# A change to a kernel

A Trainium2 kernel in raw Bass. Each change is traced through the code before it is run; then its result is given, and at the end why.

## The inputs

The reference program's inputs, by name, type and shape:

~~~text
x: float32 [3125, 256]
src: int32 [53125]
dst: int32 [53125]
edge_type_16: int32 [53125]
L0_gnn_Wf: float32 [16, 256, 256]
L0_gnn_Wb: float32 [16, 256, 256]
L0_gnn_loop_weight: float32 [256, 256]
L0_gnn_forward_bias: float32 [256]
L0_gnn_backward_bias: float32 [256]
L0_gnn_self_bias: float32 [256]
L0_mix_ln1_w: float32 [256]
L0_mix_ln1_b: float32 [256]
L0_mix_Wx: float32 [256, 256]
L0_mix_bx: float32 [256]
L0_mix_Wq: float32 [32, 32]
L0_mix_Wk: float32 [32, 32]
L0_mix_Wv: float32 [32, 32]
L0_mix_Wo: float32 [256, 256]
L0_mix_bo: float32 [256]
L0_mix_ln2_w: float32 [256]
L0_mix_ln2_b: float32 [256]
L0_mix_W1: float32 [1024, 256]
L0_mix_b1: float32 [1024]
L0_mix_W2: float32 [256, 1024]
L0_mix_b2: float32 [256]
L0_ffn_Wr: float32 [256, 8]
L0_ffn_br: float32 [8]
L0_ffn_ln_g: float32 [8, 256]
L0_ffn_ln_b: float32 [8, 256]
L0_ffn_W1: float32 [8, 256, 1024]
L0_ffn_b1: float32 [8, 1024]
L0_ffn_W2: float32 [8, 1024, 256]
L0_ffn_b2: float32 [8, 256]
~~~

## The kernel

This version passes the check below. Parts that the changes do not touch are left out, as marked.

~~~python
import concourse.bass as bass
from concourse import mybir
N, C, E, R = 3125, 256, 53125, 16
P = 128
NT = 25
NP = NT * P
EC = 416
KC, CW = 13, 32
QB, QW = 2, 16
NQ, QK, HW = EC // 8, CW // 8, 8
NG = EC // QW
GK = NT * KC
# ... lines 13 to 15 left out
NX, TOPK = 8, 2
AUX = 12 + C
TE = (P * EC + NT * (P - 1)) // P
TX = (N * TOPK + NX * (P - 1)) // P
# ... lines 20 to 28 stand in the diff
C_ROW = C_TOK + NT
C_N = C_ROW + 1
# ... lines 31 to 46 left out
def half_constants(np):
    row = np.concatenate([np.repeat(np.arange(LT), QB), np.repeat(np.arange(P), QB), np.arange(TE)])
    return np.broadcast_to(row.astype(np.float16), (P, H_N))
class Engine:
    def __init__(self, e, ns, sem):
        self.e, self.ns, self.sem, self.n = e, ns, sem, 0
    def wait(self, sem, value):
        if value > 0:
            self.e.wait_ge(sem, value)
    def link(self, ins):
        ins.then_inc(self.sem, 1)
        self.n += 1
        self.e.wait_ge(self.sem, self.n)
    def mark(self, ins):
        ins.then_inc(self.sem, 1)
        self.n += 1
    def join(self):
        self.e.wait_ge(self.sem, self.n)
    def barrier(self, sem, n, parties=4):
        self.e.drain().then_inc(sem, 1)
        self.e.wait_ge(sem, parties * n)
# ... lines 68 to 70 left out
def build(nc, a, out):
    from contextlib import ExitStack
    ctx = ExitStack()
    ds = bass.ds
# ... lines 75 to 80 left out
    with ctx:
        def sb(name, cols, dt=f32, rows=P):
            return ctx.enter_context(nc.sbuf_tensor(name, [rows, cols], dt))
        nsem = [0]
        scope = []
        def sem(name, whole=False):
            nsem[0] += 1
            s_ = nc.alloc_semaphore(f"{name}_{nsem[0]}")
            if not whole:
                scope.append(s_)
            return s_
        def sems(name, n, whole=False):
            return [sem(f"{name}{i}", whole) for i in range(n)]
        def end_of_block():
# ... lines 95 to 102 stand in the diff
        small = sb("small", 860)
        ps = [ctx.enter_context(nc.psum_tensor(f"bank{i}", [P, 512], f32)) for i in range(8)]
# ... lines 105 to 107 left out
        def ar(off, n, rows=P):
            return arena[0:rows, off:off + n]
# ... lines 110 to 121 left out
        til, base, incl, gst = (sm(NT) for _ in range(4))
# ... lines 123 to 126 left out
        brow = sb("brow", 512, bf16, 96)
        rows_o = sb("rows_o", C, bf16, 96)
        rows_2 = sb("rows_2", C, bf16, 96)
        row_sel = sb("row_sel", P, bf16, 96)
        lw = sb("lw", 512)
        kmax = sb("kmax", C)
        Pm = sb("Pm", 512)
        gmap_b = sb("gmap_bwd", TE, i32, 64)
        s_v, s_a = sem("dve", True), sem("act", True)
# ... lines 136 to 139 left out
        S = Engine(None, nc.sync, None)
        vec, act, pe = nc.vector, nc.scalar, nc.tensor
# ... lines 142 to 145 left out
        def tile_stats(src, t):
            V.mark(vec.bn_stats(st[:, ds(t * 6, 6)], src[:, ds(t * C, C)]))
# ... lines 148 to 170 left out
        def first_norm(a0, a1, i):
# ... lines 172 to 177 left out
            V.mark(vec.tensor_tensor(d, me, mo, ALU.subtract))
# ... lines 179 to 201 left out
        def norm_apply(dst, t, src, m, r):
            return vec.tensor_scalar(dst, src[:, ds(t * C, C)], m[:, ds(t, 1)], r[:, ds(t, 1)],
                                     ALU.subtract, ALU.mult)
        def three_parts(rows, raw, part):
            for j in range(3):
# ... lines 207 to 210 left out
                if j < 2:
                    V.link(vec.tensor_tensor(raw, raw, part, ALU.subtract))
        L0 = 0
        F0 = 1248
        ACCF, IDXF = 880, 7305
        WM0 = IDXF + 2 * TE
# ... lines 217 to 226 stand in the diff
        sorts = (so_f, so_b)
        ei = [ar(L0 + j * EC, EC).bitcast(i32) for j in range(3)]
# ... lines 229 to 231 left out
        key16, so_f.place, so_f.ltile = (ar(h + 208 * j, 208).bitcast(f16) for j in range(3))
        so_f.vAB = ar(h + 624, 416).bitcast(f16)
        h += 1040
        so_f.hcst = ar(h, H_N // 2).bitcast(f16)
        h += H_N // 2
        so_f.eqL = ar(h, LT * QW // 2).bitcast(f16)
        h += LT * QW // 2
        AB0 = h
        so_f.AB = [ar(AB0 + j * LT * QW, LT * QW).bitcast(f16) for j in range(2)]
        h += 2 * LT * QW
        tile_ge = ar(h, TE, NT)
        so_f.G16 = [ar(h + j * TE // 2, TE // 2, LT).bitcast(f16) for j in range(2)]
        h += TE
        so_f.S16 = [ar(R2 + 8192 + j * TE // 2, TE // 2, LT).bitcast(f16) for j in range(2)]
        so_f.L1C = [ar(h + 2 * LT * j, 2 * LT) for j in range(2)]
        h += 4 * LT
        so_f.FT = [ar(h + P * j, P, LT).bitcast(f16) for j in range(2)]
        h += 2 * P
        assert h <= IDXF and ACCF >= 2 * TE and ACCF + NT * (C + 1) <= IDXF, h
        assert R2 + 8192 <= 32768, R2 + 8192
        so_f.ohP = [work[:, 1024 + 1024 * j:2048 + 1024 * j].bitcast(f16) for j in range(2)]
        so_f.w, so_f.acc = QW, (1, 2)
        h = R1 + 8192
        so_b.place, so_b.ltile = (ar(h + 208 * j, 208).bitcast(f16) for j in range(2))
        so_b.vAB = ar(h + 416, 416).bitcast(f16)
        h += 832
        so_b.hcst = ar(h, H_N // 2).bitcast(f16)
        h += H_N // 2
        so_b.G16 = [ar(h + j * TE // 2, TE // 2, LT).bitcast(f16) for j in range(2)]
        h += TE
        so_b.L1C = [ar(h + 2 * LT * j, 2 * LT) for j in range(2)]
        h += 4 * LT
        assert h <= R1 + NT * EC, h
        h = SPARE
        so_b.FT = [ar(h + P * j, P, LT).bitcast(f16) for j in range(2)]
        h += 2 * P
        so_b.eqL = ar(h, LT * HW // 2).bitcast(f16)
        h += LT * HW // 2
        so_b.AB = [ar(h + j * LT * HW, LT * HW).bitcast(f16) for j in range(2)]
# ... lines 271 to 277 stand in the diff
            x.iotaL, x.iotaP, x.iotaT = half_views(x.hcst)
        hit = ar(R1, NT * EC // 2).bitcast(f16)
# ... lines 280 to 288 left out
        placei = [work[32:33, 512:512 + TE].bitcast(i32), gmap_b[32:33, :]]
        code, neg, row_f = work[:, 1024:1232].bitcast(f16), work[:, 1232:1232 + EC], work[:, 1648:1648 + EC]
        BD, BDk, BDv = (ar(AB0 + j * P, P) for j in range(3))
        WX, WOT = ar(AB0 + 384, 512), ar(AB0 + 896, 512)
        wp1, rp1, hp1 = (ar(AB0 + 1408 + j * 2 * NT, 2 * NT).rearrange("p (v t) -> p v t", v=2) for j in range(3))
# ... lines 294 to 304 stand in the diff
        s_r1f = sem("hits_done")
        s_l1i, s_l1, s_l1c, s_l1t, s_ft, s_gk, s_l2, s_post = (sem(n) for n in
            ("onehots_in", "chunk_mm", "chunk_out", "chunk_T", "chunk_T_out", "tile_onehot", "slots_mm",
             "slots_out"))
        def edge_values(d):
            key, other = (ei[1], ei[0]) if d == 0 else (ei[0], ei[1])
            V.link(vec.tensor_single_scalar(tmp_i, key, P - 1, op=ALU.bitwise_and))
            V.link(ts(so_f.vAB[:, EC:2 * EC], tmp_i, 1.0, ALU.add))
# ... lines 313 to 315 left out
            V.link(vec.tensor_copy(so_f.vAB[:, 0:EC], tmp_h))
# ... lines 317 to 324 left out
        def edge_counts(d):
# ... lines 326 to 328 left out
            V.link(vec.tensor_tensor(ct[:, 1:GK], sr[:, 1:GK], sr[:, 0:GK - 1], ALU.subtract))
            vec.tensor_tensor(sr, sr, ct, ALU.subtract).then_inc(s_cnt, 1)
# ... lines 331 to 335 left out
        def edge_places(d):
# ... lines 337 to 339 left out
            V.link(vec.tensor_tensor(off, Ss, Tt, ALU.subtract))
# ... lines 341 to 368 left out
            while n > 1:
                lo, m = (n + 1) // 2, n // 2
# ... lines 371 to 397 left out
            ts(gmapi[d], ps[3][0:1, 0:TE], float(NT - 1), ALU.min, float(W), ALU.mult).then_inc(s_gmr, 1)
# ... lines 399 to 442 left out
        SLOTS = 8 * NT
        COUNT, FIRST = [38, 118], 69
        def halves(s):
            lo, hi = ((x - FIRST) * 3 // 2 for x in (s, s + 1))
# ... lines 447 to 518 left out
        def chunk_out(d, k, bank):
# ... lines 520 to 522 left out
            act.activation(sorts[d].L1C[kk % 2], ps[bank][:, 0:2 * LT], ACT.Copy).then_inc(s_l1c, 1)
        def chunk_T_out(d, k, bank):
# ... lines 525 to 527 left out
            act.activation(sorts[d].FT[kk % 2], ps[bank][0:LT, 0:2 * P], ACT.Copy).then_inc(s_ft, 1)
# ... lines 529 to 540 left out
        zk = [work[:, 1024 + j * W:1024 + (j + 1) * W] for j in range(3)]
# ... lines 542 to 544 left out
        s_xn, s_tp, s_xT, s_pj, s_po, s_lp, s_la = (sem(n) for n in
            ("xn_ready", "transposed", "transposes_out", "proj_mm", "proj_out", "loop_mm", "loop_added"))
        s_td = sems("table_dma", 4)
        s_xk, s_xl, s_xr = sems("xT_kept", 2), sems("xT_again", 2), sems("xT_for_loop", 2)
        s_var, s_root = sem("var"), sem("root")
        def evacuate(s):
# ... lines 551 to 553 left out
            act.activation(ar(STG0 + s % 8 * 512, 512), ps[4 + s % 2][:, :], ACT.Copy).then_inc(s_po, 1)
# ... lines 555 to 562 left out
        def store_banks(d, t, h):
            s = 8 * (d * NT + t) + 2 * h + 2
            S.e.wait_ge(s_po, s)
            S.e.dma_start(tv[d][ds(t * P, P), h * 1024:(h + 1) * 1024],
# ... lines 567 to 577 left out
        def loop_xT(t):
            S.e.wait_ge(s_pj, 2 * SLOTS)
            S.wait(s_lp, t - 1)
# ... lines 581 to 593 stand in the diff
        def gather(e, m):
            d, j = divmod(m, EC)
            if GS <= j < RING:
                G.wait(s_sm, d * TE + j - GS + 1)
            elif m >= RING:
# ... lines 599 to 605 stand in the diff
            vec.tensor_tensor(oh_all[:, b:b + 4, :], iota.unsqueeze(1).broadcast_to(four),
                              loc[n // TE][:, c:c + 4].unsqueeze(2).broadcast_to(four),
                              ALU.is_equal).then_inc(s_oh, 1)
        def sum_tile(e, n):
# ... lines 610 to 612 left out
            if j < EC:
                m = d * EC + j
                e.wait_ge(s_ga[m % GS], 16 * (m // GS + 1))
            if n % 4 == 0:
                e.wait_ge(s_oh, n // 4 + 1)
            if n == WIDE:
# ... lines 619 to 626 stand in the diff
            for n in range(lo, hi):
                sum_tile(e, n)
        column, place = {}, {}
        def load_places(n):
            t = n % TE
            _, at = nc.values_load_multi_w_load_instructions(
# ... lines 633 to 638 stand in the diff
                gmapi[n // TE][0:1, t:t + 4], engines=(vec.engine,), min_val=0, max_val=(NT - 1) * W,
                skip_runtime_bounds_check_because="edge_places clamps the tile to NT - 1 before it multiplies by W")
            column.update((n + i, v) for i, v in enumerate(at))
        def add_sums(e, lo, hi):
            for n in range(lo, hi):
# ... lines 644 to 646 left out
                e.wait_ge(s_sm, n + 1)
                V.wait(s_ac, n)
                to = acc[d][:, ds(column.pop(n), W)]
                vec.tensor_tensor(to, to, ps[sum_bank(n)][:, 0:W], ALU.add).then_inc(s_ac, 1)
                if n % 4 == 1 and n + 3 < 2 * TE:
                    load_columns(n + 3)
                if n % 4 == 3 and n + OHS - 3 < 2 * TE:
# ... lines 654 to 660 stand in the diff
        latest, user = {}, []
        for n_ in range(2 * TE):
            user.append(latest.get(sum_bank(n_)))
            latest[sum_bank(n_)] = n_
        M1E, KME, M2E, MCE, M3E, M4E = (TE + n for n in (111, 123, 162, 169, 215, 220))
        def rows_upto(t):
            return TE - LEFT + 8 * t if t <= 3 else TE + (M1E - TE) * (t - 3) // (NT - 3)
# ... lines 668 to 674 left out
            return M4E + fed * min(k, paced) // paced + DRIFT * max(0, min(k - paced, 12)) // 12
        def mlp_upto(i):
# ... lines 677 to 683 stand in the diff
        qin = [ar(TMP + 1024 + C * j, C) for j in range(4)]
        qT = [ar(TMP + 2048 + C * j, C) for j in range(2)]
# ... lines 686 to 688 left out
        assert TMP + 3072 <= R1 + NT * EC - 512
        W1T_off, W2T_off = STG0, STG0 + 2048
        z2 = [Pm[:, j * C:(j + 1) * C] for j in range(2)]
        s_z, s_zt, s_zT, s_kq, s_kqc, s_kmx, s_q, s_qe, s_mrow = (sem(n) for n in
            ("z_row", "z_transposed", "zT", "kq_mm", "kq_out", "kmax", "q_minus_max", "q_exp", "kq_row"))
        s_mdma = sems("kq_dma", 3)
        s_xp, s_xv, s_xa = (sem(n) for n in ("mixer_products", "mixer_vectors", "mixer_copies"))
# ... lines 696 to 698 left out
        s_ki, s_qi = sems("k_in", 4), sems("q_in", 4)
        s_ks, s_ke, s_km = (sem(n) for n in ("k_minus_max", "k_exp", "kz_mm"))
        s_qt, s_qc, s_at, s_h = sem("q_transposed"), sem("qT"), sem("attn_mm"), sem("h_out")
        TURNS = (NT + 1) // 2
        EARLY = 22
        s_nm, s_z2, s_z2t, s_zc, s_m1, s_gl, s_m2, s_ad, s_bi, s_w1 = (sem(n) for n in
            ("minus_mean", "z2", "z2_transposed", "z2T", "mlp1", "gelu", "mlp2", "mlp_added", "bias_in",
             "mlp_weights"))
        def in_fours(eng, step, after=None, job=None):
# ... lines 708 to 716 left out
        def bin_positions(key, cols, bins, pos, sets, s_cnt, s_tot, bank):
            c_, t_, l_, b_, i_, end = (x[:, 0:bins] for x in (cnt, tot, til, base, incl, ends))
            views = []
            for g0, g1, hit, run in sets:
# ... lines 721 to 724 left out
                V.link(vec.tensor_tensor(h3, key.unsqueeze(1).broadcast_to(shape),
                                         iota[:, g0:g1].unsqueeze(2).broadcast_to(shape), ALU.is_equal))
# ... lines 727 to 729 left out
                V.link(vec.tensor_tensor(c_[:, g0 + 1:g1], end[:, g0 + 1:g1], end[:, g0:g1 - 1], ALU.subtract))
# ... lines 731 to 739 left out
            V.link(vec.tensor_tensor(b_, i_, l_, ALU.subtract))
            V.link(ts(b_, b_, float(P), ALU.mult, -1.0, ALU.add))
            V.link(vec.tensor_tensor(b_, b_, bank[:, 0:bins], ALU.add))
            for n, (g0, g1, h3, r3) in enumerate(views):
                V.link(vec.tensor_tensor(b_[:, g0 + 1:g1], b_[:, g0 + 1:g1], end[:, g0:g1 - 1], ALU.subtract))
                V.link(vec.tensor_tensor(r3, r3, b_[:, g0:g1].unsqueeze(2).broadcast_to([P, g1 - g0, cols]),
# ... lines 746 to 757 left out
        wr, br = sm(2 * NX), sm(NX)
        wgt = sm(2 * NT)
        key52, pos52, place52, tile52 = (sm(2 * NT) for _ in range(4))
# ... lines 761 to 769 left out
        s_cs = sem("router_sums")
# ... lines 771 to 781 left out
        PG = 10
        ohr = ar(8192, 2 * NT * P)
        ohq = [xn[:, j * 2 * NT * TX:(j + 1) * 2 * NT * TX].rearrange("p (t v q) -> p t v q", v=2, q=TX)
               for j in range(2)]
# ... lines 786 to 792 stand in the diff
            ("token_T", "token_T_out", "logits", "token_rows", "out_rows"))
        s_c5, s_t5, s_d, s_dw = sem("counts"), sem("totals"), sem("difference"), sem("ratio")
        s_o5, s_q5, s_m5, s_sl = (sem(n) for n in ("place_onehots", "tile_onehots", "slot_mm", "slots"))
# ... lines 796 to 802 left out
        s_w1x = sems("expert_weights", 4)
        s_g7, s_a7 = sems("token_gather", 4), sems("expert_rows", AR)
        s_t7, s_x7, s_h7, s_c7, s_y7, s_o7, s_sc = (sem(n) for n in
# ... lines 806 to 814 left out
        with nc.Block() as block:
            @block.gpsimd
            def _(e):
                G.e = e
                e.wait_ge(s_gmr, 2)
# ... lines 820 to 825 stand in the diff
                for m in range(EC):
                    gather(e, m)
# ... lines 828 to 833 left out
                for i, t in enumerate(SHARED):
                    xt = X1[:, ds(t * C, C)]
# ... lines 836 to 870 left out
            def _(e):
                S.e = e
                e.dma_start(cst[:, :], a["cst"]).then_inc(ld, 16)
                for j in range(4):
                    for c in range(2):
                        e.dma_start(ar(R2 + c * 4096 + j * 1024, 1024),
                                    a["Wf"][c * P:(c + 1) * P, j * 1024:(j + 1) * 1024]).then_inc(ldw[j], 16)
                for j, (a0, a1) in enumerate(XG[1:]):
                    e.dma_start(X1[:, a0 * C:a1 * C].rearrange("p (t c) -> p t c", c=C),
                                a["x"][a0 * P:a1 * P, :].rearrange("(t p) c -> p t c", p=P)).then_inc(ldx[1 + j], 16)
# ... lines 881 to 887 stand in the diff
                        load_xT(NT)
                    for h in range(4):
                        store_banks(0, t, h)
                    if t == 2:
# ... lines 892 to 902 stand in the diff
                    if t + 1 < NT:
                        load_xT(NT + t + 1)
                    for h in range(4):
                        store_banks(1, t, h)
                for j in range(2):
# ... lines 908 to 913 stand in the diff
                    e.dma_start(ar(W1T_off + c * HID, HID), a["mW1T"][c * P:(c + 1) * P, :]).then_inc(s_w1, 16)
                for j in range(8):
                    e.dma_start(ar(W2T_off + j * C, C), a["mW2T"][j * P:(j + 1) * P, :]).then_inc(s_w1, 16)
                for j, k in enumerate(("fwd_b", "bwd_b")):
                    e.dma_start(rb[j], a[k].broadcast_to([P, C])).then_inc(s_bi, 16)
                for t in range(NT):
# ... lines 920 to 922 left out
                    e.dma_start(mixd[ds(t * P, P), :], kq[t % 3]).then_inc(s_mdma[t % 3], 16)
                    if t == 20:
                        for x in range(4):
                            e.wait_ge(s_mdma[x % 3], 16 * (x // 3 + 1))
                            e.dma_start(kin[x], mixd[ds(x * P, P), 0:C]).then_inc(s_ki[x], 16)
                for j in range(3):
                    e.wait_ge(s_mdma[j], 16 * len(range(j, NT, 3)))
                for t in range(4, NT):
                    S.wait(s_km, t - 3)
                    e.dma_start(kin[t % 4], mixd[ds(t * P, P), 0:C]).then_inc(s_ki[t % 4], 16)
                for t in range(NT):
                    S.wait(s_qt, t - 3)
                    e.dma_start(qin[t % 4], mixd[ds(t * P, P), C:2 * C]).then_inc(s_qi[t % 4], 16)
                e.wait_ge(s_w1, 160)
                e.wait_ge(s_bi, 32)
                e.wait_ge(s_ac, 2 * TE)
# ... lines 939 to 942 left out
                def output(x0, x1):
                    e.dma_start(ar(WE2 + x0 * 2048, (x1 - x0) * 2048).rearrange("p (x f) -> p x f", f=2048),
                                w2[:, x0:x1, :]).then_inc(s_wx, 16)
# ... lines 946 to 952 left out
                for t in range(0, NT, 5):
                    e.dma_start(out[t * P:(t + 5) * P, :].rearrange("(t p) c -> p t c", p=P),
                                X1[:, t * C:(t + 5) * C].rearrange("p (t c) -> p t c", c=C)).then_inc(s_od, 16)
                e.dma_start(out[NP:NP + P, :], X1[:, 0:C]).then_inc(s_od, 16)
                e.wait_ge(s_sl, 1)
                for u in range(UNITS):
                    x = e.value_load(gxi[0:1, first(u):first(u) + 1], min_val=0, max_val=NX - 1)
# ... lines 960 to 965 left out
                    e.dma_start(aux[u % AR].rearrange("p (x c) -> p x c", x=1), rows_x[:, ds(x, 1), :]).then_inc(
                        s_a7[u % AR], 16)
                    e.dma_start(w1b[u % 4].rearrange("p (x k h) -> p x k h", x=1, k=2),
                                w1[:, ds(x, 1), :, :]).then_inc(s_w1x[u % 4], 16)
                for j in range(4):
                    e.wait_ge(s_w1x[j], 16 * len(range(j, UNITS, 4)))
# ... lines 972 to 978 stand in the diff
                for m in (BD, BDk, BDv):
                    vec.memset(m, 0.0).then_inc(zbd, 1)
                e.wait_ge(ldx[0], 16)
                for t in range(*XG[0]):
                    tile_stats(X1, t)
                first_norm(0, 5, 1)
                for t in range(*XG[0]):
                    norm_apply(xn[:, ds(t * C, C)], t, X1, mean, rp1[:, 0, :]).then_inc(s_xn, 1)
                for j in range(1, 3):
                    e.wait_ge(ldx[j], 16)
                    for t in range(*XG[j]):
                        tile_stats(X1, t)
                first_norm(5, NT, 2)
# ... lines 992 to 1002 stand in the diff
                V.mark(vec.tensor_copy(Pm[:, :], ps[6][:, :]))
# ... lines 1004 to 1009 left out
                edge_places(0)
# ... lines 1011 to 1017 left out
                edge_places(1)
                V.mark(vec.memset(kmax[:, :], -3.0e38))
                e.wait_ge(s_pj, SLOTS)
                for n in range(0, OHS, 4):
# ... lines 1022 to 1028 stand in the diff
                    if s == SORTED:
# ... lines 1030 to 1039 stand in the diff
                    e.wait_ge(s_qe, t + 1)
                    V.link(vec.tensor_reduce(rsum, qv, AX.X, ALU.add))
                    V.link(vec.reciprocal(rsum, rsum))
                    vec.tensor_tensor(qv, qv, rsum.unsqueeze(2).broadcast_to([P, HEADS, HD]),
                                      ALU.mult).then_inc(s_mrow, 1)
                for t in range(NT):
# ... lines 1046 to 1051 left out
                    vec.tensor_tensor(qv, qv, rmax.unsqueeze(2).broadcast_to([P, HEADS, HD]),
                                      ALU.subtract).then_inc(s_q, 1)
                    if t == 3:
                        e.wait_ge(s_zb, 1)
# ... lines 1056 to 1069 left out
                def k_less(t):
                    e.wait_ge(s_ki[t % 4], 16 * (t // 4 + 1))
                    vec.tensor_tensor(kin[t % 4], kin[t % 4], kmb, ALU.subtract).then_inc(s_ks, 1)
# ... lines 1073 to 1082 left out
                for c in range(2):
                    V.link(vec.reciprocal(den[:, c:c + 1], ps[4 + c][:, C:W]))
# ... lines 1085 to 1127 left out
                e.wait_ge(s_ac, TE)
                e.wait_ge(s_la, NT)
                degrees(0)
                for i in range(TURNS):
# ... lines 1132 to 1138 left out
                    vec.tensor_tensor(pair, pair, xn[:, ds(i * 2 * C, nu * C)], ALU.add).then_inc(s_ad, 1)
                e.wait_ge(s_ac, 2 * TE)
# ... lines 1141 to 1143 left out
                def token_stats():
# ... lines 1145 to 1148 left out
                    V.link(vec.tensor_tensor(td, me, mo, ALU.subtract))
# ... lines 1150 to 1155 left out
                    V.link(vec.tensor_tensor(l23, spread(mean), csum.unsqueeze(1).broadcast_to([P, NT, NX]),
# ... lines 1157 to 1165 left out
                io = iota[:, 0:NX].unsqueeze(1).broadcast_to([P, NT, NX])
                def spread(v):
                    return v.unsqueeze(2).broadcast_to([P, NT, NX])
# ... lines 1169 to 1172 left out
                def bias_rows(t):
                    xt = X1[:, ds(t * C, C)]
                    V.mark(vec.scalar_tensor_tensor(xt, rb[1], whas[:, ds(t, 1)], xt, ALU.mult, ALU.add))
                bias_rows(0)
                for t in range(NT):
                    xt = X1[:, ds(t * C, C)]
# ... lines 1179 to 1182 left out
                    vec.scalar_tensor_tensor(xt, acc[1][:, ds(t * W, C)], winv[:, ds(t, 1)], xt,
# ... lines 1184 to 1186 left out
                    if t > 0:
                        e.wait_ge(s_xs, t)
                        tile_stats(X1, t - 1)
                e.wait_ge(s_xs, NT)
# ... lines 1191 to 1197 stand in the diff
                V.link(vec.tensor_tensor(lg3, lg3, br.unsqueeze(1).broadcast_to([P, NT, NX]), ALU.add))
                def first_max(src, top, idx):
# ... lines 1200 to 1207 left out
                vec.tensor_tensor(v2, v2, v1, ALU.subtract).then_inc(s_d, 1)
                vd2 = vd.unsqueeze(1).broadcast_to([P, 2, NT])
# ... lines 1210 to 1232 left out
                V.link(vec.tensor_tensor(even, til[:, 0:NX], odd, ALU.subtract))
                V.mark(vec.tensor_tensor_scan(pe_, even, even, 0.0, ALU.add, ALU.max))
                V.link(vec.tensor_tensor_scan(od_, odd, odd, 0.0, ALU.add, ALU.max))
                V.link(vec.scalar_tensor_tensor(sq_, od_, pe_[:, NX - 1:NX], odd, ALU.add, ALU.subtract))
                V.mark(ts(even, odd, -1000.0, ALU.mult, 1000.0, ALU.add))
                V.link(vec.tensor_tensor(ce_, ends_, sq_, ALU.subtract))
                V.mark(vec.tensor_tensor(pe_, pe_, even, ALU.add))
                V.link(ts(ce_, ce_, od_[:, NX - 1:NX], ALU.subtract, 1.0, ALU.subtract))
                V.link(vec.tensor_tensor(ce_, ce_, odd, ALU.mult))
                slots_ = cst[:, C_TILE:C_TILE + TX].unsqueeze(1).broadcast_to([P, NX, TX])
                def per_expert(x):
                    return x.unsqueeze(2).broadcast_to([P, NX, TX])
# ... lines 1245 to 1257 left out
                for j, c0, c1 in PIECES:
                    hit_, tok_ = ohq[j][:, c0:c1, 1, :], ohq[j][:, c0:c1, 0, :]
                    shape = [P, c1 - c0, TX]
                    lo, hi = j * NT + c0, j * NT + c1
# ... lines 1262 to 1297 left out
            def _(e):
                A.e = e
                e.dma_start(X1[:, 0:5 * C].rearrange("p (t c) -> p t c", c=C),
                            a["x"][0:5 * P, :].rearrange("(t p) c -> p t c", p=P)).then_inc(ldx[0], 16)
                first_root(0, 5, 1)
                def fold_load(j):
                    if j < 6:
                        o, i = ((lncol[:, 0:2], a["ln1w"]), (lncol[:, 2:4], a["ln1b"]), (lncol[:, 4:6], a["ln2w"]),
                                (lncol[:, 6:8], a["ln2b"]), (b1col, a["mb1"]), (bxcol, a["bx"]))[j]
                        e.dma_start(o, i).then_inc(ldf, 16)
                    elif j < 12:
# ... lines 1309 to 1311 left out
                        e.dma_start(o, i[cs, :]).then_inc(ldf, 16)
                    elif j < 24:
                        m, k = ((BD, "WqT"), (BDk, "WkT"), (BDv, "Wv"))[j % 3]
                        o = slice((j - 12) // 3 * HD, (j - 12) // 3 * HD + HD)
                        if j == 12:
                            e.wait_ge(zbd, 3)
                        e.dma_start(m[o, o], a[k]).then_inc(ldf, 16)
# ... lines 1319 to 1325 stand in the diff
                    act.activation(xT[n % 2], ps[0][:, 0:C], ACT.Copy).then_inc(s_xT, 1)
                transposes_out(0)
                for s in range(SLOTS):
# ... lines 1329 to 1335 left out
                    if s % 8 == 4 and s // 8 + 1 < NT:
                        transposes_out(s // 8 + 1)
# ... lines 1338 to 1343 stand in the diff
                                   scale=rstd2[:, ds(t, 1)]).then_inc(s_z, 1)
                def z_out(t):
# ... lines 1346 to 1358 left out
                def zeros(t):
                    for c in range(2500 * t, min(2500 * t + 2500, NT * W), 833):
                        n = min(833, NT * W - c, 2500 * t + 2500 - c)
                        A.mark(act.activation(acc[1][:, c:c + n], cst[:, 0:n], ACT.Copy, scale=0.0))
                    if t == 2:
                        A.join()
                        e.sem_inc(s_zb, 1)
                for t in range(NT):
# ... lines 1367 to 1370 left out
                    act.activation(kq[t % 3], ps[4 + t % 2][:, :], ACT.Copy).then_inc(s_kqc, 1)
# ... lines 1372 to 1392 left out
                act.activation(M, ps[4][:, :], ACT.Copy).then_inc(s_xa, 1)
                for t in range(NT):
                    e.wait_ge(s_qt, t + 1)
                    A.wait(s_at, t - 1)
                    act.activation(qT[t % 2], ps[t % 2][:, 0:C], ACT.Copy).then_inc(s_qc, 1)
                    if t == EARLY + 1:
                        late_root(0, EARLY, 3)
                def normalise_pair(i):
# ... lines 1401 to 1403 left out
                    for u in range(width(i)):
                        t = i * 2 + u
                        act.activation(z2[u], xn[:, ds(t * C, C)], ACT.Identity, scale=rstd[:, ds(t, 1)],
                                       bias=mean[:, ds(t, 1)]).then_inc(s_z2, 1)
# ... lines 1408 to 1428 left out
                def token_T_out(t):
                    e.wait_ge(s_xt, t + 1)
                    A.wait(s_lg, t - 3)
                    act.activation(xkT[t % 4], ps[4 + t % 4][:, 0:C], ACT.Copy).then_inc(s_xc, 1)
# ... lines 1433 to 1435 left out
                for i, t in enumerate(SHARED):
# ... lines 1437 to 1445 left out
                for t in range(NT):
                    act.activation(xn[:, ds(t * C, C)], X1[:, ds(t * C, C)], ACT.Identity, scale=rp[:, 1, t:t + 1],
# ... lines 1448 to 1457 left out
                for g in range(2 * NT // PG):
# ... lines 1459 to 1461 left out
                    oh = ohr[:, g * PG * P:(g + 1) * PG * P]
                    act.activation(oh, oh, ACT.Relu, scale=-1.0, bias=ones[:, 0:1]).then_inc(s_o5, 1)
# ... lines 1464 to 1473 left out
            def _(e):
# ... lines 1475 to 1481 stand in the diff
                                pe.matmul(ps[1 + i][:, m * C + c * P:m * C + (c + 1) * P],
                                          WX[:, c * C + i * P:c * C + (i + 1) * P], bd, start=True, stop=True)
                    for m, bd in enumerate((BDk, BD)):
                        for c in range(2):
                            pe.matmul(ps[3][0:96, m * C + c * P:m * C + (c + 1) * P],
                                      bxcol[:, c:c + 1].broadcast_to([P, 96]), bd, start=True, stop=True)
# ... lines 1488 to 1500 left out
                for s in range(SLOTS):
                    if s % 8 == 0:
                        e.wait_ge(s_xT, s // 8 + 1)
                    if s < 8 and s % 2 == 0:
                        e.wait_ge(ldw[s // 2], 32)
# ... lines 1506 to 1510 left out
                    sort_counts(e, s)
# ... lines 1512 to 1521 stand in the diff
                    if c == 0:
                        e.wait_ge(s_xl[(NT + t) % 2], 16 * (t // 2 + 1))
                    project(1, SLOTS + s)
                    late_sort_mm(e, s)
                    sums(e, forward_upto(s), forward_upto(s + 1))
# ... lines 1527 to 1541 left out
                e.wait_ge(s_po, 2 * SLOTS)
# ... lines 1543 to 1659 left out
                def token_transpose(t):
                    e.wait_ge(s_xs, t + 1)
                    T.wait(s_xc, t - 3)
                    for k in range(2):
# ... lines 1664 to 1670 stand in the diff
                last.then_inc(s_cs, 1)
                e.wait_ge(s_ac, 2 * TE)
                token_transpose(0)
                for t in range(NT):
# ... lines 1675 to 1677 left out
                    for k in range(2):
                        last = pe.matmul(ps[0][:, t * NX:(t + 1) * NX], xkT[t % 4][:, k * P:(k + 1) * P],
                                         wr[:, k * NX:(k + 1) * NX], start=(k == 0), stop=(k == 1))
# ... lines 1681 to 1691 left out
                e.wait_ge(s_wx, 2 * 16)
                def x_transpose(u):
                    T.wait(s_x7, 2 * u)
                    for i, t in enumerate(tiles(u)):
# ... lines 1696 to 1710 left out
                def layer2(u):
                    x = e.value_load(gxi[0:1, first(u):first(u) + 1], min_val=0, max_val=NX - 1)
                    for i, t in enumerate(tiles(u)):
                        T.wait(s_o7, t - 1)
                        for j in range(8):
                            e.wait_ge(s_c7, 8 * u + j + 1)
                            h = hT7[u % 2][:, j * C + i * P:j * C + (i + 1) * P]
                            last = pe.matmul(ps[5 + t % 2][:, 0:C], h, arena[:, ds(x * 2048 + (WE2 + j * C), C)],
# ... lines 1719 to 1765 left out
~~~

## The check

Each version is built for the chip and then run in the instruction-level simulator with its race detector on. The run must end, and the outputs must be finite and agree with the reference within bounds. A version can fail by a data race, a semaphore race, a deadlock, NaN or inf, wrong values, a read of memory that it has not written, or a refusal by the build. The simulator fills memory that was never written with NaN and refuses most reads of bytes that still belong to an earlier tile. The race detector takes semaphore waits and drains, with what follows from them, as order. Queue order serves between TensorE's matmuls and transposes, except in the row-tile case below; on another engine it does not order a compute instruction's write after an earlier compute instruction's read, whatever the distance. It also counts as data races, when nothing orders them, two engines on one PSUM bank and 32-partition quadrant, reads included; two matmuls from different row tiles of one tiling mode into one bank and quadrant; and two Pool instructions in which different Q7 cores both read or both write the same 16 partitions, the cores being counted from each operand's start partition. A wait on an engine's compute instruction covers its earlier compute instructions. Most reads of SBUF or PSUM bytes last written under another tensor's name are refused, padding included.

## Change 1, to the kernel above

~~~diff
--- before.py
+++ after.py
@@ -20,9 +20,12 @@
 PAIRS = (-(-N * TOPK // P) - NX + 1) // 2
 UNITS = PAIRS + TX - 2 * PAIRS
 EPS = 1e-5
+ARENA, OHS = 34780, 8
+HB, XL, XT = 6, 12 * C + 244, 12
 HALF = 1563
 f32, i32, i16, bf16, f16 = (mybir.dt.float32, mybir.dt.int32, mybir.dt.int16, mybir.dt.bfloat16,
                             mybir.dt.float16)
+f32r = mybir.dt.float32r
 ALU, ACT, AX = mybir.AluOpType, mybir.ActivationFunctionType, mybir.AxisListType
 C_ID, C_IOTA, C_TRI, C_ONE, C_VALID = 0, 128, 256, 384, 512
 C_TILE, C_PID, C_TOK = C_VALID + NT, C_VALID + NT + TE, C_VALID + NT + TE + 1
@@ -95,8 +98,11 @@
             nc.clear_and_free_semaphores(list(scope))
             scope.clear()
             nc.all_engine_barrier()
-        arena = sb("arena", 36232)
+        arena = sb("arena", ARENA)
+        with nc.sbuf_tensor("x_lead", [P, XL], f32), nc.sbuf_tensor("halves", [P, HB * (2 * C + 2)], f32r) as half_t:
+            pass
         X1 = sb("X1", NT * C)
+        onehot = sb("onehot", OHS * P, f32r)
         xn = sb("xn", NT * C)
         cst = sb("cst", C_N)
         work = sb("work", 3074)
@@ -217,10 +223,10 @@
         STG0 = WM0 + 1536
         R1 = STG0 + 4096
         R2 = R1 + NT * EC
-        RING, OHS, GS = 32, 8, 16
+        RING, GS = 32, 16
         W = C + 1
         DRIFT = NT - 1
-        SPARE = R2 + RING * W + OHS * P
+        SPARE = R2 + RING * W
         class Sort:
             pass
         so_f, so_b = Sort(), Sort()
@@ -271,7 +277,7 @@
         h += 2 * LT * HW
         so_b.S16 = [ar(h + j * TE // 2, TE // 2, LT).bitcast(f16) for j in range(2)]
         h += TE
-        assert h <= SPARE + 2320 <= 36232, h
+        assert h <= SPARE + 2320 <= ARENA, h
         so_b.ohP = [work[:, 1024 + 512 * j:1536 + 512 * j].bitcast(f16) for j in range(2)]
         so_b.w, so_b.acc = HW, (2, 3)
         for x in sorts:
@@ -294,11 +300,11 @@
         raw_rows = work[0:96, 1024:2304]
         part_rows = work[0:96, 2304:2944].bitcast(bf16)
         W_off = [R2, R1]
-        ld, lde, ldf, ldh, ldr, zbd = (sem(n) for n in
-            ("ld_const", "ld_edges", "ld_fold", "ld_half", "ld_rows", "zero"))
+        ld, lde, ldf, zbd = (sem(n) for n in
+            ("ld_const", "ld_edges", "ld_fold", "zero"))
         ldx = sems("ld_x", 3)
         XG = ((0, 5), (5, 15), (15, NT))
-        ldw, s_wb = sems("forward_weights", 4), sem("backward_weights")
+        ldw, s_wb = sems("forward_weights", 4), sem("weights_in")
         folded, s_pmo = sem("folded"), sem("fold_out")
         s_cnt, s_tot, s_ge, s_gm, s_gmr = (sem(n) for n in
             ("counts", "totals", "tiles_from", "bin_of_tile", "bin_of_tile_out"))
@@ -581,13 +587,17 @@
             S.e.dma_start(xT[t % 2], xTd[t * P:(t + 1) * P, :]).then_inc(s_xr[t % 2], 16)
         msg = [ar(R2 + j * W, W) for j in range(RING)]
         msg_ones = ar(R2, RING * W).rearrange("p (j w) -> p j w", w=W)[:, :, C]
-        oh = [ar(R2 + RING * W + j * P, P) for j in range(OHS)]
+        oh = [onehot[:, j * P:(j + 1) * P] for j in range(OHS)]
+        hi = [half_t[:, j * (C + 2):(j + 1) * (C + 2)] for j in range(HB)]
+        hi_ones = half_t[:, 0:HB * (C + 2)].rearrange("p (j w) -> p j w", w=C + 2)[:, :, C:C + 2]
+        lo = [half_t[:, HB * (C + 2) + j * C:HB * (C + 2) + (j + 1) * C] for j in range(HB)]
         msg_all = ar(R2, RING * W)
         acc = [ar(ACCF, NT * W), ar(R1, NT * W)]
         NARROW, SEG = (1, 6, 7), (2, 3, 6, 7)
         s_ga = sems("gather", GS)
-        s_oh, s_sm, s_ac, s_ones, s_zf, s_zb = (sem(n) for n in
-            ("onehots", "segment_mm", "accumulated", "ones_set", "zero_forward", "zero_backward"))
+        s_oh, s_sm, s_ac, s_ones, s_zf, s_zb, s_hi, s_lo, ldx_again = (sem(n) for n in
+            ("onehots", "segment_mm", "accumulated", "ones_set", "zero_forward", "zero_backward", "high_halves",
+             "low_halves", "ld_x_again"))
         def last_step(m):
             d, j = divmod(m, EC)
             return d * TE + min(j + DRIFT, TE - 1)
@@ -599,7 +609,7 @@
                 G.wait(s_sm, last_step(m - RING) + 1)
             e.indirect_dma_start(msg[m % RING][:, 0:C], None, table[d], bass.IndirectOffsetOnAxis(
                 ap=idx[d][:, j:j + 1], axis=0)).then_inc(s_ga[m % GS], 16)
-        oh_all = ar(R2 + RING * W, OHS * P).rearrange("p (j c) -> p j c", c=P)
+        oh_all = onehot[:, :].rearrange("p (j c) -> p j c", c=P)
         four = [P, 4, P]
         def onehots(n):
             b, c = n % OHS, n % TE
@@ -619,8 +629,15 @@
                 e.wait_ge(s_post, 2)
             if user[n] is not None:
                 e.wait_ge(s_ac, user[n] + 1)
-            pe.matmul(ps[sum_bank(n)][:, 0:W], oh[n % OHS], msg_all[:, ds(place.pop(n), W)],
-                      start=True, stop=True).then_inc(s_sm, 1)
+            if n in rank:
+                i = rank[n]
+                e.wait_ge(s_lo, i + 1)
+                pe.matmul(ps[sum_bank(n)][:, 0:C + 2], oh[n % OHS], hi[i % HB], start=True, stop=False)
+                pe.matmul(ps[sum_bank(n)][:, 0:C], oh[n % OHS], lo[i % HB], start=False, stop=True).then_inc(s_sm, 1)
+                place.pop(n)
+            else:
+                pe.matmul(ps[sum_bank(n)][:, 0:W], oh[n % OHS].bitcast(f32), msg_all[:, ds(place.pop(n), W)],
+                          start=True, stop=True).then_inc(s_sm, 1)
             if n % 4 == 1 and n + 3 < 2 * TE:
                 load_places(n + 3)
         def sums(e, lo, hi):
@@ -633,6 +650,28 @@
                 placei[n // TE][0:1, t:t + 4], engines=(pe.engine,), min_val=0, max_val=(RING - 1) * W,
                 skip_runtime_bounds_check_because="edge_places takes the tile modulo RING before it multiplies by W")
             place.update((n + i, v) for i, v in enumerate(at))
+        high_at, low_at = {}, {}
+        def load_halves(eng, at, n):
+            _, v = nc.values_load_multi_w_load_instructions(
+                placei[0][0:1, n:n + 4], engines=(eng.engine,), min_val=0, max_val=(RING - 1) * W,
+                skip_runtime_bounds_check_because="edge_places takes the tile modulo RING before it multiplies by W")
+            at.update((n + i, x) for i, x in enumerate(v) if n + i in rank)
+        def high_half(e, n):
+            i = rank[n]
+            if n % 4 == 1:
+                load_halves(act, high_at, n - 1)
+            for m in range(n - 1, n + 1):
+                e.wait_ge(s_ga[m % GS], 16 * (m // GS + 1))
+            if i >= HB:
+                e.wait_ge(s_sm, split[i - HB] + 1)
+            act.activation(hi[i % HB][:, 0:C], msg_all[:, ds(high_at.pop(n), C)], ACT.Copy).then_inc(s_hi, 1)
+        def low_half(e, n):
+            i = rank[n]
+            if n % 4 == 1:
+                load_halves(vec, low_at, n - 1)
+            e.wait_ge(s_hi, i + 1)
+            vec.tensor_tensor(lo[i % HB], msg_all[:, ds(low_at.pop(n), C)], hi[i % HB][:, 0:C],
+                              ALU.subtract).then_inc(s_lo, 1)
         def load_columns(n):
             t = n % TE
             _, at = nc.values_load_multi_w_load_instructions(
@@ -654,7 +693,11 @@
                     onehots(n + OHS - 3)
         LEFT = 24
         def forward_upto(s):
-            return min(TE - LEFT, max(0, (s - 2) * (TE - LEFT) // (SLOTS - 4)))
+            return min(TE - LEFT, max(0, (s - 4) * (TE - LEFT) // (SLOTS - 6)))
+        def halves_upto(s, ahead):
+            return min(TE - LEFT, forward_upto(s + 1) + ahead) if s >= 4 else 0
+        split = [n for n in range(TE - LEFT) if n % 2 == 1]
+        rank = {n: i for i, n in enumerate(split)}
         WIDE = forward_upto(SORTED + 1)
         def sum_bank(n):
             return NARROW[n % len(NARROW)] if n < WIDE else SEG[n % len(SEG)]
@@ -677,7 +720,7 @@
             return mlp_step(16 * i)
         kq = [ar(SPARE + 512 * j, 512) for j in range(3)]
         KXT, M = ar(SPARE + 1536, C), ar(SPARE + 1792, 512)
-        assert SPARE + 2304 <= 36232
+        assert SPARE + 2304 <= ARENA
         TMP = R1 + NT * W
         rb = [ar(R1 + NT * EC - 512 + j * C, C) for j in range(2)]
         kin = [ar(TMP + C * j, C) for j in range(4)]
@@ -786,7 +829,7 @@
         rbw = [ar(TMP + j * C, C) for j in range(4)]
         SHARED = [t for t in range(NT) if t % 3]
         ROWS = ((0, 5), (5, 10), (10, 15), (15, 20), (20, NT))
-        s_w, s_wx = sem("router_in"), sem("experts_in")
+        s_wx = sem("experts_in")
         s_deg, s_bw, s_pb = (sem(n) for n in ("degrees", "bias_rows", "bias_added"))
         s_za, s_xs, s_nm2 = (sem(n) for n in ("token_norm", "token_sum", "token_stats"))
         s_xt, s_xc, s_lg, s_xo, s_od = (sem(n) for n in
@@ -820,6 +863,7 @@
                 nc.gpsimd.memset(acc[0], 0.0).then_inc(s_zf, 1)
                 e.wait_ge(s_pj, SLOTS)
                 nc.gpsimd.memset(msg_ones, 1.0).then_inc(s_ones, 1)
+                nc.gpsimd.memset(hi_ones.bitcast(f32), 1.0).then_inc(s_ones, 1)
                 e.wait_ge(s_post, 1)
                 for h in range(4):
                     e.wait_ge(s_td[h], 16 * NT)
@@ -881,7 +925,7 @@
                 e.dma_start(ei[1], a["dst"]).then_inc(lde, 16)
                 e.dma_start(ei[0], a["src"]).then_inc(lde, 16)
                 e.dma_start(ei[2], a["et"]).then_inc(lde, 16)
-                e.dma_start(so_f.hcst, a["half"]).then_inc(ldh, 16)
+                e.dma_start(so_f.hcst, a["half"]).then_inc(lde, 16)
                 for t in range(NT):
                     keep_xT(t)
                     if t == NT - 1:
@@ -892,11 +936,11 @@
                         for c in range(2):
                             e.dma_start(lw[:, c * C:(c + 1) * C], a["lw"][c * P:(c + 1) * P, :]).then_inc(s_wb, 16)
                         for c in range(2):
-                            e.dma_start(wr[:, c * NX:(c + 1) * NX], a["Wr"][c * P:(c + 1) * P, :]).then_inc(s_w, 16)
-                        e.dma_start(br, a["br"].broadcast_to([P, NX])).then_inc(s_w, 16)
+                            e.dma_start(wr[:, c * NX:(c + 1) * NX], a["Wr"][c * P:(c + 1) * P, :]).then_inc(s_wb, 16)
+                        e.dma_start(br, a["br"].broadcast_to([P, NX])).then_inc(s_wb, 16)
                     if t == 19:
                         e.wait_ge(s_r1f, 2)
-                        e.dma_start(so_b.hcst, a["half"]).then_inc(ldh, 16)
+                        e.dma_start(so_b.hcst, a["half"]).then_inc(lde, 16)
                         for c in range(2):
                             e.dma_start(ar(R1 + c * 4096, 4096), a["Wb"][c * P:(c + 1) * P, :]).then_inc(s_wb, 16)
                 for t in range(NT):
@@ -908,6 +952,9 @@
                     e.wait_ge(s_xk[j], 16 * len(range(j, NT, 2)))
                 for t in range(2):
                     loop_xT(t)
+                e.wait_ge(s_sm, split[-1] + 1)
+                e.dma_start(X1[:, XT * C:NT * C].rearrange("p (t c) -> p t c", c=C),
+                            a["x"][XT * P:NT * P, :].rearrange("(t p) c -> p t c", p=P)).then_inc(ldx_again, 16)
                 for h in range(4):
                     e.wait_ge(s_td[h], 16 * 2 * NT)
                 for c in range(2):
@@ -972,7 +1019,7 @@
                 e.wait_ge(s_wx, 2 * 16)
                 e.wait_ge(s_od, 6 * 16)
                 e.wait_ge(s_xo, 16 * len(ROWS))
-                e.wait_ge(s_w, 3 * 16)
+                e.wait_ge(s_wb, 7 * 16)
             @block.vector
             def _(e):
                 V.e = e
@@ -992,11 +1039,10 @@
                 for t in range(5, NT):
                     norm_apply(xn[:, ds(t * C, C)], t, X1, mean, rp1[:, 0, :]).then_inc(s_xn, 1)
                 second_norm()
-                e.wait_ge(lde, 48)
-                e.wait_ge(ldh, 16)
+                e.wait_ge(lde, 4 * 16)
                 edge_values(0)
                 e.wait_ge(folded, 1)
-                e.wait_ge(ldr, 3 * 16)
+                e.wait_ge(ldf, 27 * 16)
                 V.mark(vec.tensor_copy(row_sel[:, :], cst[0:96, C_ROW:C_ROW + 1].broadcast_to([96, P])))
                 for c in range(2):
                     V.mark(vec.tensor_copy(ar(WM0 + c * 768, 512), ps[1 + c][:, :]))
@@ -1022,7 +1068,7 @@
                     onehots(n)
                 e.wait_ge(s_gmr, 2)
                 e.wait_ge(s_zf, 1)
-                e.wait_ge(ldh, 32)
+                e.wait_ge(lde, 5 * 16)
                 for s in range(SLOTS):
                     for g, step in LATE_OPS.get(s, ()):
                         edge_onehots(1, g, step)
@@ -1030,10 +1076,15 @@
                         edge_slots(1)
                         for j in range(3):
                             V.link(vec.memset(zk[j][:, C:W], 1.0))
+                    for n in range(halves_upto(s - 1, 2), halves_upto(s, 2)):
+                        if n in rank:
+                            low_half(e, n)
                     add_sums(e, forward_upto(s), forward_upto(s + 1))
                 def loop_added(t):
                     x1 = X1[:, ds(t * C, C)]
                     e.wait_ge(s_lp, t + 1)
+                    if t == XT:
+                        e.wait_ge(ldx_again, 16)
                     vec.scalar_tensor_tensor(x1, ps[1][:, 0:C], 2.0, x1, ALU.mult, ALU.add).then_inc(s_la, 1)
                 def q_rest(t):
                     qv = kq[t % 3][:, C:2 * C].rearrange("p (h s) -> p h s", s=HD)
@@ -1191,7 +1242,7 @@
                 tile_stats(X1, NT - 1)
                 V.join()
                 token_stats()
-                e.wait_ge(s_w, 3 * 16)
+                e.wait_ge(s_wb, 7 * 16)
                 e.wait_ge(s_lg, NT)
                 V.link(vec.tensor_tensor(lg3, ps[0][:, 0:L].rearrange("p (t e) -> p t e", e=NX), l23, ALU.subtract))
                 V.link(vec.tensor_tensor(lg3, lg3, spread(rp[:, 0, :]), ALU.mult))
@@ -1319,7 +1370,7 @@
                     else:
                         k = ("self_b", "bo", "mb2")[j - 24]
                         e.dma_start(raw_rows[:, 512 + (j - 24) * C:512 + (j - 23) * C],
-                                    a[k].broadcast_to([96, C])).then_inc(ldr, 16)
+                                    a[k].broadcast_to([96, C])).then_inc(ldf, 16)
                 def transposes_out(n):
                     e.wait_ge(s_tp, n + 1)
                     A.wait(s_xk[n % 2], 16 * (n // 2))
@@ -1338,6 +1389,9 @@
                 for s in range(SLOTS):
                     evacuate(SLOTS + s)
                     late_sort_copies(s)
+                    for n in range(halves_upto(s - 1, 4), halves_upto(s, 4)):
+                        if n in rank:
+                            high_half(e, n)
                 def z_row(n):
                     t = n % NT
                     act.activation(zk[n % 3][:, 0:C], xn[:, ds(t * C, C)], ACT.Copy,
@@ -1475,7 +1529,7 @@
                 T.e = e
                 e.wait_ge(ld, 16)
                 def folds():
-                    e.wait_ge(ldf, 24 * 16)
+                    e.wait_ge(ldf, 27 * 16)
                     for i in range(2):
                         for m, bd in enumerate((BDk, BD)):
                             for c in range(2):
@@ -1512,10 +1566,10 @@
                     sort_mm(e, s)
                     if s % 8 == 3 and s // 8 + 1 < NT:
                         transpose_x(s // 8 + 1)
-                e.wait_ge(s_wb, 4 * 16)
+                e.wait_ge(s_wb, 7 * 16)
                 e.wait_ge(s_post, 1)
                 e.wait_ge(s_gmr, 2)
-                e.wait_ge(s_ones, 1)
+                e.wait_ge(s_ones, 2)
                 e.wait_ge(s_xT, NT)
                 for s in range(SLOTS):
                     t, c = s // 8, s % 8
@@ -1664,7 +1718,7 @@
                         last = pe.transpose(ps[4 + t % 4][:, k * P:(k + 1) * P], X1[:, t * C + k * P:t * C + (k + 1) * P],
                                             ident)
                     last.then_inc(s_xt, 1)
-                e.wait_ge(s_w, 3 * 16)
+                e.wait_ge(s_wb, 7 * 16)
                 e.wait_ge(s_ad, TURNS)
                 for k in range(2):
                     last = pe.matmul(ps[1][:, 0:NX], ones, wr[:, k * NX:(k + 1) * NX], start=(k == 0), stop=(k == 1))
~~~

### Trace

1. Hunks in order.
- Constants: `ARENA` 34780, `OHS` 8, `HB` 6, `XL` 3316, `XT` 12, `f32r`.
- `half_t` (f32r) is allocated behind `x_lead` and freed, so it lies over `X1`; `onehot` (f32r) is new.
- `SPARE` drops `OHS * P`; two asserts use `ARENA`.
- `ldh` merges into `lde`, `ldr` into `ldf`, `s_w` into `s_wb`.
- `oh` and `oh_all` move to `onehot`; `hi`, `hi_ones`, `lo`, `s_hi`, `s_lo`, `ldx_again` are new.
- `sum_tile`: two f32r matmuls for odd n below 416.
- `load_halves`, `high_half` (ScalarE), `low_half` (VectorE).
- `forward_upto` starts later; `halves_upto`, `split`, `rank`.
- Pool memset of `hi_ones`.
- Sync: merged increments, reload of `X1` tiles 12 to 24.
- Vector, Scalar, Tensor: new wait values, calls of the halves, a wait in `loop_added`.

2. Arena. TE = 56423 // 128 = 440, WM0 = 8185, STG0 = 9721, R1 = 13817, R2 = 24217, SPARE = 24217 + 8224 = 32441. SPARE + 2320 = 34761, within 34780. SBUF use changes by −1452 + 1024 words, so it shrinks. The expert-phase offsets such as `WE2` are left out.

3. Does the moved SPARE hit live data? `so_f.S16` spans 32409 to 32849; `so_b.FT` (from 32441) and `so_b.eqL` now lie on it. ScalarE writes FT in `late_sort_copies(s)`, after `evacuate(SLOTS + s)`; the wait inside it is left out, but it copies a projection that TensorE issues after `wait_ge(s_post, 1)`. VectorE writes eqL in `edge_onehots(1, ...)`, after `wait_ge(s_pj, SLOTS)`. The line that last reads S16 is left out.

4. Extent of the alias. 6 × 514 = 3084 words, and 3316 + 3084 = 6400 = NT × C: 13264 + 12336 = 25600 bytes, exactly `X1`. 13264 is a multiple of 16 but not of 32. Any padding after `x_lead` would push the tail of `lo[5]` into `oh[0]`. The Trainium skill does not say whether the allocator pads; by the printed sizes the fit is exact.

5. First write into the alias. The `hi_ones` memset follows `wait_ge(s_gmr, 2)` and `wait_ge(s_pj, SLOTS)`. `s_gmr` reaches 2 in `edge_places(1)`, a VectorE instruction after `tile_stats`, `norm_apply` and `second_norm`, so VectorE's earlier reads of `X1` are covered. All three Pool memsets start at partition 0, so the cores match. TensorE waits `s_ones` ≥ 2, the full count.

6. Names. `hi[i][:, 0:C]` is written by ScalarE, columns C and C+1 by the memset, `lo` by VectorE, all under `halves` and before the matmul reads them (`s_lo`, `s_ones`). The alias begins at word 3316, inside tile 12 (3072 to 3327), so the reload from `XT * C` renews every overwritten byte under `X1`. It waits `s_sm` ≥ 416: sum 415 waited `s_lo` ≥ 208, and that subtract waited `s_hi` ≥ 208. `loop_added(12)` waits `ldx_again`; the order of the `loop_added` calls is left out.

7. Loop by hand, with `forward_upto(s)` = (s−4) × 416 // 194. Step 4: value 2 at s+1, so ScalarE does n = 1, 3, 5 and VectorE n = 1, 3. n = 1 loads places 0 to 3, n = 5 loads 4 to 7, so n = 3 and 7 find their entry. Step 100: sums 205 and 206, halves up to 211 and 209 exclusive of 212 and 210. Step 197: `forward_upto(198)` = 416, so all halves are issued by then; n = 413 loads 412 to 415. `placei[0]` is read on ScalarE behind a projection that follows TensorE's `wait_ge(s_gmr, 2)`.

8. Are the gathers landed when ScalarE reads? `high_half(n)` waits for gathers n−1 and n; over n = 1, 3, 5 and on, that is every gather up to n, the set TensorE waited for at step n. VectorE inherits this through `s_hi`. Can gather m+16 meet ScalarE's wait for gather m? For 16 ≤ j < 32 gather j waits `s_sm` ≥ j−15, and for j ≥ 32 it waits `s_sm` ≥ j−7. Both imply sum j−16, whose wait saw gather j−16 complete. Each multiple of 16 therefore has one source.

9. Ring reuse. A gather overwrites `msg` after `s_sm` of `last_step`; an odd sum completes after `s_lo`, hence after both engines' reads of `msg`. `hi[i % 6]` waits `s_sm` ≥ `split[i−6]` + 1 (i = 6, n = 13: 2), covering the matmuls and the earlier subtract. `lo[i % 6]` follows `s_hi` ≥ i+1 and so that same wait. The increment sits on the second matmul, and the Trainium skill, TensorE page, states that matmuls complete in program order.

10. A cycle? ScalarE at step s handles n ≤ `forward_upto(s+1)` + 3 and needs sums up to n−8 (gather) and n−12 (slot). A step advances at most 3 sums, so these belong to TensorE's step s−1 or earlier. VectorE's `low_half` at step s needs ScalarE's step s, which needs `project` of step s, issued before that step's sums. Sum n needs mostly the add of n−3 or n−4 and onehots issued after an add at most n−5, all from earlier steps. Sync's wait for 416 comes after all `store_banks`. The printed waits form no loop.

11. Merged semaphores. `lde`: four DMAs, wait 64; the fifth is issued after `wait_ge(s_r1f, 2)`, and the wait is then 80. The line that increments `s_r1f` is left out. `s_wb`: 2 + 2 + 1 + 2 = 7 DMAs, every wait 112. `ldf`: 24 + 3 = 27 DMAs, both printed waits 432. `folds` now also needs loads 24 to 26; where `fold_load` and `folds` are called is left out.

12. PSUM and operands. The first matmul writes 258 columns with `start=True`; the second adds on columns 0 to 255 with `start=False`. By the Trainium skill, PSUM page, the first clears the bank's bits and sets those of its columns, so the second accumulates. Column 256 holds the count; the add reads 0:257. hi + lo restores the message up to rounding of lo. Even sums read `oh` as f32 beside f32 messages. The ones are written as f32 and read as f32r; the Trainium skill does not say whether the build accepts that.

13. Weighing. No printed line gives a certain fault. Open points, by when they would be met: the build's treatment of the f32 memset and the arena size, the `ldf` wait in `folds`, then padding of `x_lead`. The riskiest new access is ScalarE's and VectorE's write into `half_t` over `X1`, closed by the `s_gmr` wait before it and by `wait_ge(s_sm, split[-1] + 1)` with `ldx_again` after it. The forecast is a pass, with moderate confidence.

Verdict before the run: it passes the check (chance of passing: 52 in 100).

### Result

The version failed with a data race.

~~~text
RaceCondition: Single-core race (core 0)
WRITE(halves) without proper synchronization with prior op READ(onehot) which is PE instruction #985, but this WRITE is only synchronized with PE instructions through #982.
Prior Instruction I-28219 :  PE Matmult out=[dt.float32@bank7_set:[[512, 128], [1, 257]]] in=[dt.float32@arena_set:R[PE_tmp_28217][[34780, 128], [1, 257]], dt.float32@onehot_set:[[1024, 128], [1, 128]]] start_tensor_calc=True stop_tensor_calc=True tile_size=(128, 128) tile_position=(0, 0)  update:S[segment_mm_67]++1
Current Instruction I-6418 : DVE TensorTensor out=[dt.float32r@halves_set+2828:[[3084, 128], [1, 256]]] in=[dt.float32@arena_set:R[DVE_tmp_6423][[34780, 128], [1, 256]], dt.float32r@halves_set+1290:[[3084, 128], [1, 256]]] op=AluOpType.subtract  update:S[low_halves_73]++1
~~~

## Trying a fix

Step 4 names it: `x_lead` is padded. The write at `halves` + 2828 is `lo[5]` (1548 + 1280); the read at `onehot` + 0 is `oh[0]`. With 32-byte padding, 13264 becomes 13280 bytes, so four words cross. `XL` must be a multiple of eight words, at most 3316.

~~~diff
--- before.py
+++ after.py
@@ -22,5 +22,5 @@
 EPS = 1e-5
 ARENA, OHS = 34780, 8
-HB, XL, XT = 6, 12 * C + 244, 12
+HB, XL, XT = 6, 12 * C + 240, 12
 HALF = 1563
 f32, i32, i16, bf16, f16 = (mybir.dt.float32, mybir.dt.int32, mybir.dt.int16, mybir.dt.bfloat16,
~~~

`XL` = 3312 makes 13248 bytes, a multiple of 32 and of 64. The halves then end at word 6396, padded to 6400, the end of `X1`, so `onehot` stays clear. The start still lies in tile 12, which the reload renews. SBUF totals are unchanged. The remaining risk is a fault hidden behind this early stop: the order of the `loop_added` calls, the reuse of `so_f.S16` bytes, or a merged semaphore. A pass is more likely than not. Chance of passing: 77 in 100.

The patched version passed the check.

The run confirms that the lower `XL` clears the race; it does not fix the allocator's step, and the patched version was not run on a chip. This cures the fault by moving bytes, with no wait added, at the price of four words of `X1` left unused behind the alias. "`XL` must be a multiple of eight words" is too strict: with the same 32-byte rounding, 3311 would also start `halves` at 13248 bytes.

## Why change 1 failed

A freed spacer places an alias only after its size has been rounded up by the allocator, and an alias that leaves no slack cannot absorb the rounding. That the start moves is shown by the message and the repair; the 32-byte step is likely.

Before the change there was no alias over `X1`, and the one-hots lay inside `arena`. At the failing addresses a chip could be harmed: the subtract can overwrite one-hot columns before sum 8 reads them (not run).

The trace in hindsight. Step 4 named the fault, then closed with "by the printed sizes the fit is exact". It took `halves` to start at byte 13264, and step 13, which lists its open points by when they would be met, put this one last and still forecast a pass.

Step 9 checked `lo[i % 6]` only against readers of `halves`. Running step 8 of the VectorE loop would have shown `low_half(e, 11)` issued after printed waits for sums below `forward_upto(8)` = 8 only. No printed wait orders it after sum 8, the first to read `oh[0]` into bank 7, so a shift into `oh[0]` meant a data race.

Step 6's "The alias begins at word 3316" is false for the failing version; the start is later, likely 3320. Step 13 calls the write into `half_t` closed, but the waits that it names guard `X1` alone, not `oh[0]`. In step 7, `forward_upto(101)` is 208, so loop step 100 issues sums 205, 206 and 207. The lines behind the other open points of step 13 stand unchanged in the patched version, which passed.

To carry over. When a freed spacer tensor places an alias over a later tensor with no slack, redo the sum with the spacer's size rounded up to a multiple of 32 bytes. If the tail then enters the next tensor and no wait orders the two users, count it as a likely data race.
